# Normalisation tail reworked: image 0 centred while the inverse deviation is computed, its first half stored in quarters, shifts rebuilt from scale and mean

A Trainium2 kernel in raw Bass, reviewed for correctness before it was run.

## The reference

~~~python
import numpy as np
import jax
import jax.numpy as jnp
def _softmax(x, axis=-1):
    return jax.nn.softmax(x, axis=axis)
def _gelu(x):
    return jax.nn.gelu(x, approximate=True)
def _silu(x):
    return jax.nn.silu(x)
def _sigmoid(x):
    return jax.nn.sigmoid(x)
def _layernorm(x, axis=-1, eps=1e-05):
    m = jnp.mean(x, axis=axis, keepdims=True)
    v = jnp.var(x, axis=axis, keepdims=True)
    return (x - m) / jnp.sqrt(v + eps)
def _scatter_add(tgt, idx, src, axis=0):
    return tgt.at[idx].add(src)
def _segment_sum(src, seg, n):
    return jax.ops.segment_sum(src, seg, n)
kernel_name = 'mk_conv_seq_d2_conv_nchw256_r2_9fb0ec'
def setup_inputs(seed: int=0):
    np.random.seed(seed)
    _w = jnp.asarray
    def _rec_inputs():
        import jax
        import jax.numpy as jnp
        _gk = jax.random.key(seed)
        x = 7.22e-05 + 1 * jax.random.normal(jax.random.fold_in(_gk, 1), (8, 128, 32, 32), jnp.float32)
        return x
    x = _rec_inputs()
    def _L0_conv_setup():
        import jax, jax.numpy as jnp
        import numpy as np
        C = 128
        C_BAR = C // 8
        key = jax.random.key(seed)
        ks = jax.random.split(key, 8)
        B, H, W = (8, 32, 32)
        s = lambda fan_in: 1.0 / np.sqrt(fan_in)
        x = jax.random.normal(ks[0], (B, C, H, W), dtype=jnp.float32)
        Wf = jax.random.normal(ks[1], (C_BAR, C), dtype=jnp.float32) * s(C)
        bf = jax.random.normal(ks[2], (C_BAR,), dtype=jnp.float32) * 0.01
        Wg = jax.random.normal(ks[3], (C_BAR, C), dtype=jnp.float32) * s(C)
        bg = jax.random.normal(ks[4], (C_BAR,), dtype=jnp.float32) * 0.01
        Wh = jax.random.normal(ks[5], (C, C), dtype=jnp.float32) * s(C)
        bh = jax.random.normal(ks[6], (C,), dtype=jnp.float32) * 0.01
        gamma = jnp.full((1,), 0.5, dtype=jnp.float32)
        return {'x': x, 'Wf': Wf, 'bf': bf, 'Wg': Wg, 'bg': bg, 'Wh': Wh, 'bh': bh, 'gamma': gamma}
    _L0_conv_all = _L0_conv_setup()
    _L0_conv_in = {k: v for k, v in _L0_conv_all.items() if k in ('Wf', 'bf', 'Wg', 'bg', 'Wh', 'bh', 'gamma')}
    del _L0_conv_all
    def _L1_conv_setup():
        import jax, jax.numpy as jnp
        import numpy as np
        NUM_GROUPS = 32
        NUM_FEATURES = 128
        EPS = 1e-05
        key = jax.random.key(seed)
        x = jax.random.normal(key, (32, NUM_FEATURES, 32, 32), dtype=jnp.float32)
        gamma = jnp.ones((NUM_FEATURES,), jnp.float32)
        beta = jnp.zeros((NUM_FEATURES,), jnp.float32)
        return {'x': x, 'gamma': gamma, 'beta': beta}
    _L1_conv_all = _L1_conv_setup()
    _L1_conv_in = {k: v for k, v in _L1_conv_all.items() if k in ('gamma', 'beta')}
    del _L1_conv_all
    return {'x': x, 'L0_conv_Wf': _L0_conv_in['Wf'], 'L0_conv_bf': _L0_conv_in['bf'], 'L0_conv_Wg': _L0_conv_in['Wg'], 'L0_conv_bg': _L0_conv_in['bg'], 'L0_conv_Wh': _L0_conv_in['Wh'], 'L0_conv_bh': _L0_conv_in['bh'], 'L0_conv_gamma': _L0_conv_in['gamma'], 'L1_conv_gamma': _L1_conv_in['gamma'], 'L1_conv_beta': _L1_conv_in['beta']}
def reference(x, L0_conv_Wf, L0_conv_bf, L0_conv_Wg, L0_conv_bg, L0_conv_Wh, L0_conv_bh, L0_conv_gamma, L1_conv_gamma, L1_conv_beta):
    import jax
    import jax.numpy as jnp
    def _L0_conv_ref(x, Wf, bf, Wg, bg, Wh, bh, gamma):
        import jax, jax.numpy as jnp
        import numpy as np
        C = 128
        C_BAR = C // 8
        B, Cc, H, W = x.shape
        N = H * W
        xf = x.reshape(B, Cc, N)
        x_f = jnp.einsum('oc,bcn->bon', Wf, xf) + bf[None, :, None]
        x_g = jnp.einsum('oc,bcn->bon', Wg, xf) + bg[None, :, None]
        x_h = jnp.einsum('oc,bcn->bon', Wh, xf) + bh[None, :, None]
        s = jnp.einsum('bci,bcj->bij', x_f, x_g)
        beta = jax.nn.softmax(s, axis=-1)
        o = jnp.einsum('bci,bij->bcj', x_h, beta).reshape(B, Cc, H, W)
        return x + gamma[0] * o
    def _L1_conv_ref(x, gamma, beta):
        import jax, jax.numpy as jnp
        import numpy as np
        NUM_GROUPS = 32
        NUM_FEATURES = 128
        EPS = 1e-05
        B, C, H, W = x.shape
        k = NUM_FEATURES // NUM_GROUPS
        x_flat = x.reshape(B, C, H * W)
        nrm = jnp.linalg.norm(x_flat, axis=2, keepdims=True)
        x_n = x_flat / jnp.maximum(nrm, 1e-12)
        cos = jnp.einsum('bcn,bdn->cd', x_n, x_n) / B
        _, idx = jax.lax.top_k(-jnp.abs(cos).T, k)
        s = x.sum(axis=(2, 3))
        sq = (x * x).sum(axis=(2, 3))
        gs = s + s[:, idx[:, 1:]].sum(axis=-1)
        gsq = sq + sq[:, idx[:, 1:]].sum(axis=-1)
        N = k * H * W
        mean = gs / N
        var = gsq / N - mean * mean
        inv = jax.lax.rsqrt(var + EPS)
        x_hat = (x - mean[:, :, None, None]) * inv[:, :, None, None]
        return gamma[None, :, None, None] * x_hat + beta[None, :, None, None]
    def _gn(v, G=32, eps=1e-05):
        B_, C_, H_, W_ = v.shape
        g = v.reshape(B_, G, C_ // G, H_, W_)
        m = jnp.mean(g, axis=(2, 3, 4), keepdims=True)
        s = jnp.var(g, axis=(2, 3, 4), keepdims=True)
        return ((g - m) / jnp.sqrt(s + eps)).reshape(v.shape)
    def _ln_c(v, eps=1e-06):
        m = jnp.mean(v, axis=1, keepdims=True)
        s = jnp.var(v, axis=1, keepdims=True)
        return (v - m) / jnp.sqrt(s + eps)
    def _ln_t(v, eps=1e-05):
        m = jnp.mean(v, axis=-1, keepdims=True)
        s = jnp.var(v, axis=-1, keepdims=True)
        return (v - m) / jnp.sqrt(s + eps)
    def _to_tokens(v):
        B_, C_, H_, W_ = v.shape
        return v.reshape(B_, C_, H_ * W_).transpose(0, 2, 1)
    def _from_tokens(t, like):
        B_, C_, H_, W_ = like.shape
        return t.transpose(0, 2, 1).reshape(B_, C_, H_, W_)
    x = _L0_conv_ref(x, L0_conv_Wf, L0_conv_bf, L0_conv_Wg, L0_conv_bg, L0_conv_Wh, L0_conv_bh, L0_conv_gamma)
    x = _L1_conv_ref(x, L1_conv_gamma, L1_conv_beta)
    return x
_drawn_inputs = setup_inputs
def setup_inputs(seed=0):
    import zlib
    import numpy as np
    out = dict(_drawn_inputs(seed))
    spreads = {'L1_conv_gamma': (1.0, 0.2), 'L1_conv_beta': (0.0, 0.1)}
    factors = {'L0_conv_bf': 5.102, 'L0_conv_bg': 8.0, 'L0_conv_bh': 3.777}
    for name, (base, spread) in spreads.items():
        noise = np.random.default_rng([zlib.crc32(name.encode()), seed]).standard_normal(out[name].shape)
        drawn = base * np.exp(spread * noise) if base else spread * noise
        out[name] = jnp.asarray(drawn.astype(out[name].dtype))
    for name, factor in factors.items():
        out[name] = (out[name] * factor).astype(out[name].dtype)
    return out
~~~

## The kernel before

This version passed the check below.

~~~python
from contextlib import ExitStack
import numpy as np
import concourse.bass as bass
from concourse import mybir
F32 = mybir.dt.float32
F32R = mybir.dt.float32r
BF16 = mybir.dt.bfloat16
U32 = mybir.dt.uint32
ALU = mybir.AluOpType
ACT = mybir.ActivationFunctionType
AX_X = mybir.AxisListType.X
P = 128
BANK = 512
AHEAD = 4
PROBS = 6
PARTS = 5
PARTNERS = 3
NORM_FLOOR = 1e-12
GN_EPS = 1e-5
WARM_UPS = 8
WFG, BFG, NMASK, GAMMA, GNG, GNB, WHT = 0, 128, 129, 130, 131, 132, 133
BH, IDENT, IOTA, WIDE = WHT + 128, WHT + 256, WHT + 384, WHT + 512
WHOLE_FIRST = (0, 1, 2, 3, 4, 5, 6, 7)
WHOLE_LATER = (1, 4)
WHOLE_LAST = (1, 3, 5, 6)
SCORED_FIRST = (3, 5, 6, 7, 9, 10, 11, 12)
def build(nc, x, wide, out):
    B, C, N = x.shape
    T = N // P
    H = N // BANK
    KP = 4 * 16
    TH = T // H
    L = B - 1
    TILES = T * B
    assert C == P and H == 2 and T == 8 and B >= 3
    def is_split(n):
        return n % T not in (WHOLE_FIRST if n < T else WHOLE_LATER if n < T * L else WHOLE_LAST)
    SPLIT_TILES = [n for n in range(TILES) if is_split(n)]
    split_at = {n: i for i, n in enumerate(SPLIT_TILES)}
    def scored_by(n):
        return SCORED_FIRST[max(n, 0)] if n < T else min(n + AHEAD + 1, TILES)
    def handled(n, lag):
        if n < T:
            return range(scored_by(n - 1), scored_by(n))
        return range(scored_by(max(n - 1 - lag, T - 1)), scored_by(max(n - lag, T - 1)))
    def due(n, first, later):
        def through(k):
            return min(k + (first if k < T else later) + 1, TILES)
        return range(through(n - 1), through(n))
    with ExitStack() as ctx:
        def sb(name, shape, dt=F32):
            return ctx.enter_context(nc.sbuf_tensor(name, shape, dt))
        def ps(name, shape):
            return ctx.enter_context(nc.psum_tensor(name, shape, F32))
        def sem(name):
            return ctx.enter_context(nc.semaphore(name))
        xy = sb("xy", [P, B, N])
        wd = sb("wd", [P, WIDE])
        warm = sb("warm", [P, BANK], BF16)
        low_bias = sb("low_bias", [P, 1])
        fg_neg = sb("fg_neg", [P, N], F32R)
        fg_parts = [sb(f"fg_parts{i}", [P, N], F32R) for i in range(2)]
        g_rows = [sb(f"g_rows{i}", [P, N], F32R) for i in range(2)]
        values = [sb(f"values{i}", [P, T, P]) for i in range(2)]
        probs = [sb(f"probs{i}", [P, N]) for i in range(PROBS)]
        vnorm = [sb(f"vnorm{i}", [P, P]) for i in range(T)]
        probs_high = [sb(f"probs_high{i}", [P, N], F32R) for i in range(PARTS)]
        probs_low = [sb(f"probs_low{i}", [P, N], F32R) for i in range(PARTS)]
        v_high = [sb(f"v_high{i}", [P, P], F32R) for i in range(T)]
        v_low = [sb(f"v_low{i}", [P, P], F32R) for i in range(T)]
        nmax = sb("nmax", [P, T])
        rsum = sb("rsum", [P, T])
        rinv = sb("rinv", [P, T])
        v_sums = sb("v_sums", [P, T])
        squares = sb("squares", [P, N])
        yT = sb("yT", [P, T, 2 * P], F32R)
        gram_high = sb("gram_high", [P, P])
        gram_rows = sb("gram_rows", [P, P])
        sums = sb("sums", [P, H, B])
        last_sq = sb("last_sq", [P, H])
        stats = sb("stats", [P, 2 * B])
        nsq = sb("nsq", [P, B])
        rnorm = sb("rnorm", [P, B])
        mhalf = sb("mhalf", [P, B])
        cos = sb("cos", [P, P])
        half_cos = sb("half_cos", [P, P])
        others = sb("others", [P, P])
        y_turned = sb("y_turned", [P, T, P])
        nabs = sb("nabs", [P, P])
        top = sb("top", [P, 8])
        top_at = sb("top_at", [P, 8], U32)
        partner = sb("partner", [P, PARTNERS, P], BF16)
        ident_b = sb("ident_b", [P, P], BF16)
        memberT = sb("memberT", [P, P])
        shares = sb("shares", [P, 2 * B])
        mean = sb("mean", [P, B])
        msq = sb("msq", [P, B])
        var = sb("var", [P, B])
        inv = sb("inv", [P, B])
        scl = sb("scl", [P, B])
        msc = sb("msc", [P, B])
        minv = sb("minv", [P, B])
        shf = sb("shf", [P, B])
        s_ps = [ps(f"s_ps{i}", [P, N]) for i in range(2)]
        o_ps = ps("o_ps", [P, N])
        w_ps = ps("w_ps", [P, N])
        head_in = [sem("head_in0"), sem("head_in1")]
        x_in = [None] + [sem(f"x_in{b}") for b in range(1, B)]
        table_in = sem("table_in")
        wfg_in = sem("wfg_in")
        const_in = sem("const_in")
        warm_set = sem("warm_set")
        halves_set = sem("halves_set")
        zeros_set = sem("zeros_set")
        bias_ready = sem("bias_ready")
        fg_proj = sem("fg_proj")
        neg_ready = sem("neg_ready")
        parts_ready = sem("parts_ready")
        g_head = sem("g_head")
        g_moved = [sem("g_moved0"), sem("g_moved1")]
        v_proj = sem("v_proj")
        v_ready = sem("v_ready")
        scores = sem("scores")
        max_ready = sem("max_ready")
        exp_done = sem("exp_done")
        rinv_ready = sem("rinv_ready")
        high_ready = sem("high_ready")
        low_ready = sem("low_ready")
        vh_ready = sem("vh_ready")
        vl_ready = sem("vl_ready")
        vn_ready = sem("vn_ready")
        first_half = sem("first_half")
        attended = sem("attended")
        y_ready = sem("y_ready")
        sq_ready = sem("sq_ready")
        sq_last = sem("sq_last")
        sums_ready = sem("sums_ready")
        nsq_ready = sem("nsq_ready")
        rnorm_ready = sem("rnorm_ready")
        yT_made = sem("yT_made")
        yT_high = sem("yT_high")
        yT_ready = sem("yT_ready")
        gram_made = sem("gram_made")
        gram_half = sem("gram_half")
        gram_scaled = sem("gram_scaled")
        gram_turned = sem("gram_turned")
        gram_added = sem("gram_added")
        half_turned = sem("half_turned")
        others_added = sem("others_added")
        turned_in = [sem("turned_in0"), sem("turned_in1")]
        tail = sem("tail")
        ident_ready = sem("ident_ready")
        partners_ready = sem("partners_ready")
        member_T = sem("member_T")
        memberT_ready = sem("memberT_ready")
        mom_made = sem("mom_made")
        var_ready = sem("var_ready")
        inv_ready = sem("inv_ready")
        scale_ready = sem("scale_ready")
        shift_ready = sem("shift_ready")
        v_out = sem("v_out")
        a_head = sem("a_head")
        a_out = sem("a_out")
        stored = sem("stored")
        ident = wd[:, IDENT:IDENT + P]
        halves = [slice(h * BANK, (h + 1) * BANK) for h in range(H)]
        f_rows, g_part_rows = slice(0, KP), slice(KP, P)
        ACT_IMAGES = [b for b in range(B) if b % 3 == 2]
        VEC_IMAGES = [b for b in range(1, B) if b % 3 != 2]
        GROUPS = [slice(0, 1), slice(1, 3), slice(3, B)]
        def shifts_for(b):
            return next(n for n, g in enumerate(GROUPS) if b < g.stop) + 1
        block = ctx.enter_context(nc.Block())
        @block.sync
        def _(sp):
            for h in range(H):
                sp.dma_start(xy[:, 0, halves[h]], x[0][:, halves[h]]).then_inc(head_in[h], 16)
            for b in range(1, B):
                if b == 2:
                    sp.wait_ge(const_in, 16)
                sp.dma_start(xy[:, b, :], x[b]).then_inc(x_in[b], 16)
            for b in range(1, B):
                for h in range(H):
                    sp.wait_ge(parts_ready, H * b + h + 1)
                    sp.dma_start(g_rows[b % 2][f_rows, halves[h]].bitcast(F32),
                                 fg_parts[b % 2][g_part_rows, halves[h]].bitcast(F32)).then_inc(g_moved[h], 16)
            sp.wait_ge(v_out, 1)
            sp.dma_start(out[0][:, halves[0]], xy[:, 0, halves[0]]).then_inc(stored, 16)
            sp.wait_ge(a_head, 1)
            sp.dma_start(out[0][:, halves[1]], xy[:, 0, halves[1]]).then_inc(stored, 16)
            for n, b in enumerate(VEC_IMAGES):
                sp.wait_ge(v_out, n + 2)
                sp.dma_start(out[b], xy[:, b, :]).then_inc(stored, 16)
            sp.wait_ge(stored, 16 * (B + 1))
        @block.gpsimd
        def _(pool):
            nc.gpsimd.memset(mhalf[:, :], -0.5).then_inc(halves_set, 1)
            pool.wait_ge(halves_set, 1)
            for i in range(2):
                nc.gpsimd.memset(g_rows[i][g_part_rows, :].bitcast(F32), 0.0).then_inc(zeros_set, 1)
            pool.wait_ge(zeros_set, 2)
            def low_part(n):
                i = split_at[n]
                pool.wait_ge(high_ready, i + 1)
                nc.gpsimd.tensor_tensor(probs_low[i % PARTS][:, :], probs[n % PROBS][:, :],
                                        probs_high[i % PARTS][:, :].bitcast(F32),
                                        ALU.subtract).then_inc(low_ready, 1)
            def invert_norm(b):
                if b < L:
                    pool.wait_ge(sq_ready, b + 1)
                    nc.gpsimd.tensor_scalar(nsq[:, b:b + 1], stats[:, b + B:b + B + 1], NORM_FLOOR ** 2, None,
                                            ALU.max).then_inc(nsq_ready, 1)
                else:
                    pool.wait_ge(sq_ready, B)
                    pool.wait_ge(sq_last, 1)
                    nc.gpsimd.tensor_scalar(nsq[:, L:B], last_sq[:, 0:1], last_sq[:, 1:2], NORM_FLOOR ** 2,
                                            ALU.add, ALU.max).then_inc(nsq_ready, 1)
                pool.wait_ge(nsq_ready, b + 1)
                nc.gpsimd.tensor_tensor(rnorm[:, b:b + 1], nsq[:, b:b + 1], mhalf[:, 0:1],
                                        ALU.pow).then_inc(rnorm_ready, 1)
            def low_values(n):
                t = n % T
                pool.wait_ge(vn_ready, n + 1)
                pool.wait_ge(vh_ready, split_at[n] + 1)
                nc.gpsimd.tensor_tensor(v_low[t][:, :], vnorm[t][:, :], v_high[t][:, :].bitcast(F32),
                                        ALU.subtract).then_inc(vl_ready, 1)
            for b in range(B):
                for t in range(T):
                    slot = T * b + t
                    for n in handled(slot, 3):
                        if is_split(n):
                            low_part(n)
                    for n in due(slot, 2, 1):
                        if is_split(n):
                            low_values(n)
                    if b > 0 and t == 3:
                        invert_norm(b - 1)
            invert_norm(L)
            pool.wait_ge(table_in, 1)
            pool.wait_ge(var_ready, 1)
            for g in GROUPS:
                nc.gpsimd.tensor_tensor(inv[:, g], var[:, g], mhalf[:, g], ALU.pow).then_inc(inv_ready, 1)
        @block.scalar
        def _(act):
            act.dma_start(wd[:, 0:WHT], wide[:, 0:WHT]).then_inc(wfg_in, 16)
            act.dma_start(wd[:, WHT:WIDE], wide[:, WHT:WIDE]).then_inc(const_in, 16)
            act.wait_ge(halves_set, 1)
            nc.scalar.activation(inv[:, 0:1], mhalf[:, 0:1], ACT.Exp).then_inc(table_in, 1)
            def negate_high(b, h):
                act.wait_ge(fg_proj, H * b + h + 1)
                if b > 0:
                    act.wait_ge(parts_ready, H * (b - 1) + h + 1)
                nc.scalar.activation(fg_neg[:, halves[h]], w_ps[:, halves[h]], ACT.Identity,
                                     bias=low_bias[:, 0:1], scale=wd[:, NMASK:NMASK + 1]).then_inc(neg_ready, 1)
            def exp(n):
                act.wait_ge(max_ready, n + 1)
                if n >= PROBS:
                    act.wait_ge(attended, n - PROBS + 1)
                nc.scalar.activation(probs[n % PROBS][:, :], s_ps[n % 2][:, :], ACT.Exp,
                                     bias=nmax[:, n % T:n % T + 1],
                                     accum_out=rsum[:, n % T:n % T + 1]).then_inc(exp_done, 1)
            def high_part(n):
                i = split_at[n]
                act.wait_ge(exp_done, n + 1)
                if i >= PARTS:
                    act.wait_ge(attended, SPLIT_TILES[i - PARTS] + 1)
                nc.scalar.activation(probs_high[i % PARTS][:, :], probs[n % PROBS][:, :],
                                     ACT.Copy).then_inc(high_ready, 1)
            def high_values(n):
                b, t = divmod(n, T)
                act.wait_ge(rinv_ready, n + 1)
                act.wait_ge(v_ready, H * b + t // TH + 1)
                if b > 0:
                    act.wait_ge(attended, n - T + 1)
                nc.scalar.activation(v_high[t][:, :], values[b % 2][:, t, :], ACT.Copy,
                                     scale=rinv[:, t:t + 1]).then_inc(vh_ready, 1)
            act.wait_ge(wfg_in, 16)
            act.wait_ge(bias_ready, 1)
            for h in range(H):
                negate_high(0, h)
            for n in range(SCORED_FIRST[0]):
                exp(n)
            for b in range(B):
                for t in range(T):
                    slot = T * b + t
                    for n in handled(slot, 1):
                        exp(n)
                        if b == 0 and is_split(n):
                            high_part(n)
                    if b > 0:
                        for n in handled(slot, 2):
                            if is_split(n):
                                high_part(n)
                    for n in due(slot, 2, 2):
                        if is_split(n):
                            high_values(n)
                    if b == 0 and t == 0:
                        negate_high(1, 0)
                    if b == 0 and t == 1:
                        negate_high(1, 1)
                    if t == 7 and b + 2 < B:
                        negate_high(b + 2, 0)
                    if t == 0 and 0 < b < L:
                        negate_high(b + 1, 1)
                    if t == 2 and b > 0:
                        act.wait_ge(y_ready, H * b)
                        nc.scalar.activation(squares[:, :], xy[:, b - 1, :], ACT.Square,
                                             accum_out=stats[:, b - 1 + B:b + B]).then_inc(sq_ready, 1)
                    if t == 4 and b > 0:
                        act.wait_ge(yT_made, b)
                        nc.scalar.activation(yT[:, :, 0:P], w_ps[:, :].rearrange("p (t c) -> p t c", c=P),
                                             ACT.Copy).then_inc(yT_high, 1)
            act.wait_ge(y_ready, H * L + 1)
            nc.scalar.activation(squares[:, halves[0]], xy[:, L, halves[0]], ACT.Square,
                                 accum_out=last_sq[:, 0:1]).then_inc(sq_ready, 1)
            act.wait_ge(yT_made, L + 1)
            nc.scalar.activation(y_turned[:, 0:TH, :], s_ps[0][:, halves[0]].rearrange("p (t c) -> p t c", c=P),
                                 ACT.Copy).then_inc(turned_in[0], 1)
            act.wait_ge(shift_ready, 1)
            nc.scalar.activation(xy[:, 0, halves[1]], xy[:, 0, halves[1]], ACT.Identity, bias=shf[:, 0:1],
                                 scale=scl[:, 0:1]).then_inc(a_head, 1)
            for n, b in enumerate(ACT_IMAGES):
                act.wait_ge(shift_ready, shifts_for(b))
                nc.scalar.activation(xy[:, b, :], xy[:, b, :], ACT.Identity, bias=shf[:, b:b + 1],
                                     scale=scl[:, b:b + 1]).then_inc(a_out, 1)
                act.wait_ge(a_out, n + 1)
                act.dma_start(out[b], xy[:, b, :]).then_inc(stored, 16)
        @block.vector
        def _(dve):
            def row_max(n):
                dve.wait_ge(scores, n + 1)
                nc.vector.reduce_max(nmax[:, n % T:n % T + 1], s_ps[n % 2][:, :], AX_X,
                                     negate=True).then_inc(max_ready, 1)
            def invert_sum(n):
                dve.wait_ge(exp_done, n + 1)
                nc.vector.reciprocal(rinv[:, n % T:n % T + 1], rsum[:, n % T:n % T + 1]).then_inc(rinv_ready, 1)
            def scale_values(n):
                b, t = divmod(n, T)
                dve.wait_ge(rinv_ready, n + 1)
                dve.wait_ge(v_ready, H * b + t // TH + 1)
                if b > 0:
                    dve.wait_ge(attended, n - T + 1)
                nc.vector.tensor_scalar(vnorm[t][:, :], values[b % 2][:, t, :], rinv[:, t:t + 1], 0.0,
                                        ALU.mult, ALU.add, accum_out=v_sums[:, t:t + 1]).then_inc(vn_ready, 1)
            def parts(to, rows, h, done):
                nc.vector.scalar_tensor_tensor(to, w_ps[rows, halves[h]], wd[rows, BFG:BFG + 1],
                                               fg_neg[rows, halves[h]].bitcast(F32), ALU.add,
                                               ALU.add).then_inc(done, 1)
            def make_parts(b, h):
                dve.wait_ge(neg_ready, H * b + h + 1)
                parts(fg_parts[b % 2][:, halves[h]], slice(0, P), h, parts_ready)
            def add_value_bias(b, h, source):
                dve.wait_ge(v_proj, H * b + h + 1)
                bias = wd[:, BH:BH + P].rearrange("p (a c) -> p a c", a=1).to_broadcast([P, TH, P])
                nc.vector.tensor_tensor(values[b % 2][:, h * TH:(h + 1) * TH, :],
                                        source[:, halves[h]].rearrange("p (t c) -> p t c", c=P),
                                        bias, ALU.add).then_inc(v_ready, 1)
            def residual(b, h):
                nc.vector.scalar_tensor_tensor(xy[:, b, halves[h]], o_ps[:, halves[h]], wd[:, GAMMA:GAMMA + 1],
                                               xy[:, b, halves[h]], ALU.mult, ALU.add,
                                               accum_out=sums[:, h, b:b + 1]).then_inc(y_ready, 1)
            def low_part(tiles, source):
                nc.vector.tensor_tensor(yT[:, tiles, P:2 * P], source.rearrange("p (t c) -> p t c", c=P),
                                        yT[:, tiles, 0:P].bitcast(F32), ALU.subtract).then_inc(yT_ready, 1)
            def scale_gram(b, product):
                dve.wait_ge(gram_made, b + 1)
                dve.wait_ge(rnorm_ready, b + 1)
                nc.vector.tensor_scalar(gram_high[:, :], product[:, 0:P], rnorm[:, b:b + 1], 0.5,
                                        ALU.mult, ALU.mult).then_inc(gram_half, 1)
                dve.wait_ge(gram_half, b + 1)
                nc.vector.scalar_tensor_tensor(gram_rows[:, :], product[:, P:2 * P], rnorm[:, b:b + 1],
                                               gram_high[:, :], ALU.mult, ALU.add).then_inc(gram_scaled, 1)
            def add_gram(b, turned):
                dve.wait_ge(gram_turned, b + 1)
                dve.wait_ge(gram_added, b + 1)
                nc.vector.scalar_tensor_tensor(half_cos[:, :], turned, rnorm[:, b:b + 1], half_cos[:, :],
                                               ALU.mult, ALU.add).then_inc(gram_added, 1)
            nc.vector.memset(warm[:, :], 0.0).then_inc(warm_set, 1)
            nc.vector.memset(half_cos[:, :], 0.0).then_inc(gram_added, 1)
            dve.wait_ge(wfg_in, 16)
            nc.vector.tensor_tensor(low_bias[:, :], wd[:, BFG:BFG + 1], wd[:, NMASK:NMASK + 1],
                                    ALU.mult).then_inc(bias_ready, 1)
            for h in range(H):
                dve.wait_ge(neg_ready, h + 1)
                parts(g_rows[0][f_rows, halves[h]], g_part_rows, h, g_head)
                if h == 0:
                    make_parts(0, 0)
            dve.wait_ge(const_in, 16)
            add_value_bias(0, 0, o_ps)
            row_max(0)
            add_value_bias(0, 1, o_ps)
            row_max(1)
            invert_sum(0)
            make_parts(0, 1)
            row_max(2)
            scale_values(0)
            invert_sum(1)
            scale_values(1)
            nc.vector.tensor_copy(ident_b[:, :], ident).then_inc(ident_ready, 1)
            for b in range(B):
                for t in range(T):
                    slot = T * b + t
                    if t == 0 and b > 0:
                        dve.wait_ge(attended, T * b)
                        for h in range(H):
                            residual(b - 1, h)
                    if t == 1 and b < L:
                        make_parts(b + 1, 0)
                    if t == 2 and b == 0:
                        make_parts(1, 1)
                    if t in (2, 3) and 0 < b < L:
                        add_value_bias(b + 1, t - 2, w_ps)
                    if t in (3, 4) and b == 0:
                        add_value_bias(1, t - 3, w_ps)
                    if t == 5 and b > 0:
                        dve.wait_ge(yT_high, b)
                        for h in range(H):
                            low_part(slice(h * TH, (h + 1) * TH), w_ps[:, halves[h]])
                    if t == 6 and b > 0:
                        scale_gram(b - 1, w_ps)
                    if t == 7 and b > 0:
                        add_gram(b - 1, w_ps[:, BANK:BANK + P])
                    for n in handled(slot, 0):
                        row_max(n)
                    if t == 1 and 0 < b < L:
                        make_parts(b + 1, 1)
                    for n in due(slot, 2, 3):
                        invert_sum(n)
                    for n in due(slot, 2, 2):
                        scale_values(n)
            for h in range(H):
                if h == 0:
                    dve.wait_ge(first_half, 1)
                else:
                    dve.wait_ge(attended, TILES)
                residual(L, h)
            dve.wait_ge(y_ready, H * B)
            nc.vector.scalar_tensor_tensor(squares[:, halves[1]], xy[:, L, halves[1]], 1.0, xy[:, L, halves[1]],
                                           ALU.mult, ALU.mult, accum_out=last_sq[:, 1:2]).then_inc(sq_last, 1)
            dve.wait_ge(yT_made, L + 2)
            nc.vector.tensor_copy(y_turned[:, TH:T, :],
                                  s_ps[1][:, halves[0]].rearrange("p (t c) -> p t c", c=P)).then_inc(turned_in[1], 1)
            dve.wait_ge(gram_added, B)
            dve.wait_ge(half_turned, 1)
            nc.vector.tensor_tensor(others[:, :], w_ps[:, 0:P], half_cos[:, :], ALU.add).then_inc(others_added, 1)
            dve.wait_ge(sq_ready, B)
            dve.wait_ge(sq_last, 1)
            nc.vector.tensor_tensor(stats[:, 2 * B - 1:2 * B], last_sq[:, 0:1], last_sq[:, 1:2],
                                    ALU.add).then_inc(sums_ready, 1)
            dve.wait_ge(y_ready, H * B)
            nc.vector.tensor_tensor(stats[:, 0:B], sums[:, 0, :], sums[:, 1, :], ALU.add).then_inc(sums_ready, 1)
            dve.wait_ge(gram_made, B)
            dve.wait_ge(rnorm_ready, B)
            nc.vector.tensor_scalar(gram_rows[:, :], o_ps[:, 0:P], rnorm[:, L:B], None,
                                    ALU.mult).then_inc(gram_scaled, 1)
            steps = [0]
            def step(instruction):
                steps[0] += 1
                instruction.then_inc(tail, 1)
                dve.wait_ge(tail, steps[0])
            dve.wait_ge(gram_turned, B)
            dve.wait_ge(others_added, 1)
            step(nc.vector.scalar_tensor_tensor(cos[:, :], o_ps[:, BANK:BANK + P], rnorm[:, L:B], others[:, :],
                                                ALU.mult, ALU.add))
            step(nc.vector.scalar_tensor_tensor(nabs[:, :], cos[:, :], -1.0, cos[:, :], ALU.mult, ALU.min))
            step(nc.vector.max(top[:, :], nabs[:, :]))
            step(nc.vector.max_index(top_at[:, :], top[:, :], nabs[:, :]))
            iota = wd[:, IOTA:IOTA + P].rearrange("p (a c) -> p a c", a=1).to_broadcast([P, PARTNERS, P])
            at = top_at[:, 1:PARTNERS + 1].rearrange("p (k a) -> p k a", a=1).to_broadcast([P, PARTNERS, P])
            nc.vector.tensor_tensor(partner[:, :, :], iota, at, ALU.is_equal).then_inc(partners_ready, 1)
            dve.wait_ge(sums_ready, 2)
            nc.vector.tensor_scalar(shares[:, :], stats[:, :], 1.0 / ((PARTNERS + 1) * N), None,
                                    ALU.mult).then_inc(sums_ready, 1)
            dve.wait_ge(member_T, 1)
            nc.vector.tensor_copy(memberT[:, :], w_ps[:, 0:P]).then_inc(memberT_ready, 1)
            dve.wait_ge(mom_made, 1)
            step(nc.vector.tensor_copy(mean[:, :], o_ps[:, 0:B]))
            step(nc.vector.tensor_tensor(msq[:, :], mean[:, :], mean[:, :], ALU.mult))
            nc.vector.scalar_tensor_tensor(var[:, :], o_ps[:, B:2 * B], GN_EPS, msq[:, :], ALU.add,
                                           ALU.subtract).then_inc(var_ready, 1)
            step(nc.vector.tensor_scalar(msc[:, :], mean[:, :], wd[:, GNG:GNG + 1], -1.0, ALU.mult, ALU.mult))
            for n, g in enumerate(GROUPS):
                dve.wait_ge(inv_ready, n + 1)
                nc.vector.tensor_scalar(scl[:, g], inv[:, g], wd[:, GNG:GNG + 1], None,
                                        ALU.mult).then_inc(scale_ready, 1)
                if n == 0:
                    nc.vector.tensor_scalar(shf[:, g], msc[:, g], inv[:, g], wd[:, GNB:GNB + 1], ALU.mult,
                                            ALU.add).then_inc(shift_ready, 1)
                else:
                    step(nc.vector.tensor_tensor(minv[:, g], inv[:, g], msc[:, g], ALU.mult))
                    nc.vector.tensor_scalar(shf[:, g], minv[:, g], wd[:, GNB:GNB + 1], None,
                                            ALU.add).then_inc(shift_ready, 1)
                dve.wait_ge(scale_ready, n + 1)
                dve.wait_ge(shift_ready, n + 1)
                if n == 0:
                    nc.vector.tensor_scalar(xy[:, 0, halves[0]], xy[:, 0, halves[0]], scl[:, 0:1], shf[:, 0:1],
                                            ALU.mult, ALU.add).then_inc(v_out, 1)
                for b in VEC_IMAGES:
                    if shifts_for(b) == n + 1:
                        nc.vector.tensor_scalar(xy[:, b, :], xy[:, b, :], scl[:, b:b + 1], shf[:, b:b + 1],
                                                ALU.mult, ALU.add).then_inc(v_out, 1)
        @block.tensor
        def _(pe):
            def keep_warm(to):
                for _ in range(WARM_UPS):
                    nc.tensor.matmul(to[:, halves[0]], warm[:, 0:P], warm[:, :], start=True, stop=True)
            def project_fg(b, h):
                nc.tensor.matmul(w_ps[:, halves[h]], wd[:, WFG:WFG + P], xy[:, b, halves[h]],
                                 start=True, stop=True).then_inc(fg_proj, 1)
            def project_values(b, to, h):
                for t in range(h * TH, (h + 1) * TH):
                    last = nc.tensor.matmul(to[:, t * P:(t + 1) * P], xy[:, b, t * P:(t + 1) * P],
                                            wd[:, WHT:WHT + P], start=True, stop=True)
                last.then_inc(v_proj, 1)
            def score(n):
                b, t = divmod(n, T)
                if n >= 2:
                    pe.wait_ge(exp_done, n - 1)
                if t == 0 and b > 0:
                    pe.wait_ge(g_moved[0], 16 * b)
                    pe.wait_ge(g_moved[1], 16 * b)
                if t % TH == 0:
                    pe.wait_ge(parts_ready, H * b + t // TH + 1)
                for h in halves:
                    last = nc.tensor.matmul(s_ps[n % 2][:, h], fg_parts[b % 2][:, t * P:(t + 1) * P],
                                            g_rows[b % 2][:, h], start=True, stop=True)
                last.then_inc(scores, 1)
            def attend(n):
                b, t = divmod(n, T)
                if is_split(n):
                    i = split_at[n]
                    pe.wait_ge(vl_ready, i + 1)
                    pe.wait_ge(low_ready, i + 1)
                    high, low = probs_high[i % PARTS], probs_low[i % PARTS]
                    products = [(v_high[t], high), (v_low[t], high), (v_high[t], low)]
                else:
                    pe.wait_ge(vn_ready, n + 1)
                    products = [(vnorm[t], probs[n % PROBS])]
                for h in range(H):
                    if t == 0 and b > 0:
                        pe.wait_ge(y_ready, H * (b - 1) + h + 1)
                    for k, (weights, rows) in enumerate(products):
                        last = nc.tensor.matmul(o_ps[:, halves[h]], weights[:, :], rows[:, halves[h]],
                                                start=(t == 0 and k == 0),
                                                stop=(t == T - 1 and k == len(products) - 1))
                    if h == 0 and n == TILES - 1:
                        last.then_inc(first_half, 1)
                last.then_inc(attended, 1)
            def transposes(source, to, tiles, first=0):
                for t in tiles:
                    last = nc.tensor.transpose(to[:, (t - first) * P:(t - first + 1) * P],
                                               source[:, t * P:(t + 1) * P], ident)
                return last
            def gram(to, tiles):
                for t in tiles:
                    last = nc.tensor.matmul(to[:, 0:2 * P], yT[:, t, 0:P], yT[:, t, :], start=(t == 0),
                                            stop=(t == T - 1))
                return last
            def turn_gram(b, to):
                pe.wait_ge(gram_scaled, b + 1)
                nc.tensor.transpose(to, gram_rows[:, :], ident).then_inc(gram_turned, 1)
            def next_fg(b, h):
                pe.wait_ge(x_in[b], 16)
                if b == 1:
                    pe.wait_ge(parts_ready, h + 1)
                    pe.wait_ge(g_head, h + 1)
                elif b == 2:
                    pe.wait_ge(v_ready, H + h + 1)
                elif h == 0:
                    pe.wait_ge(gram_scaled, b - 2)
                else:
                    pe.wait_ge(gram_added, b - 1)
                project_fg(b, h)
            def turn_y(b):
                if b < L:
                    pe.wait_ge(v_ready, H * (b + 2))
                else:
                    pe.wait_ge(gram_added, b)
                transposes(xy[:, b - 1, :], w_ps, range(T)).then_inc(yT_made, 1)
            def next_values(b, h):
                pe.wait_ge(parts_ready, H * b + h + 1)
                project_values(b, w_ps, h)
            pe.wait_ge(warm_set, 1)
            keep_warm(o_ps)
            pe.wait_ge(wfg_in, 16)
            for h in range(H):
                pe.wait_ge(head_in[h], 16)
                project_fg(0, h)
            pe.wait_ge(const_in, 16)
            for h in range(H):
                project_values(0, o_ps, h)
            pe.wait_ge(zeros_set, 2)
            pe.wait_ge(g_head, H)
            for n in range(SCORED_FIRST[0]):
                score(n)
            pe.wait_ge(v_ready, H)
            for b in range(B):
                for t in range(T):
                    slot = T * b + t
                    for n in handled(slot, 0):
                        score(n)
                    if b == 0 and t < 2:
                        next_fg(1, t)
                    if t == 7 and b + 2 < B:
                        next_fg(b + 2, 0)
                    if t == 0 and 0 < b < L:
                        next_fg(b + 1, 1)
                    attend(slot)
                    if t in (1, 2) and 0 < b < L:
                        next_values(b + 1, t - 1)
                    if t in (2, 3) and b == 0:
                        next_values(1, t - 2)
                    if t == 3 and b > 0:
                        turn_y(b)
                    if t == 5 and b > 0:
                        pe.wait_ge(yT_ready, H * b)
                        gram(w_ps, range(T)).then_inc(gram_made, 1)
                    if t == 6 and b > 0:
                        turn_gram(b - 1, w_ps[:, BANK:BANK + P])
            pe.wait_ge(gram_added, B)
            nc.tensor.transpose(w_ps[:, 0:P], half_cos[:, :], ident).then_inc(half_turned, 1)
            for h in range(H):
                pe.wait_ge(y_ready, H * L + 1 + h)
                transposes(xy[:, L, :], s_ps[h], range(h * TH, (h + 1) * TH), first=h * TH).then_inc(yT_made, 1)
            for t in range(T):
                if t % TH == 0:
                    pe.wait_ge(turned_in[t // TH], 1)
                last = nc.tensor.matmul(o_ps[:, 0:P], y_turned[:, t, :], y_turned[:, t, :], start=(t == 0),
                                        stop=(t == T - 1))
            last.then_inc(gram_made, 1)
            turn_gram(L, o_ps[:, BANK:BANK + P])
            pe.wait_ge(others_added, 1)
            pe.wait_ge(ident_ready, 1)
            nc.tensor.matmul(w_ps[:, 0:P], ident_b[:, :], ident_b[:, :], start=True, stop=False)
            pe.wait_ge(partners_ready, 1)
            for k in range(PARTNERS):
                last = nc.tensor.matmul(w_ps[:, 0:P], partner[:, k, :], ident_b[:, :], start=False,
                                        stop=(k == PARTNERS - 1))
            last.then_inc(member_T, 1)
            pe.wait_ge(memberT_ready, 1)
            pe.wait_ge(sums_ready, 3)
            nc.tensor.matmul(o_ps[:, 0:2 * B], memberT[:, :], shares[:, :], start=True, stop=True).then_inc(mom_made, 1)
def kernel(x, L0_conv_Wf, L0_conv_bf, L0_conv_Wg, L0_conv_bg, L0_conv_Wh, L0_conv_bh, L0_conv_gamma,
           L1_conv_gamma, L1_conv_beta):
    import concourse.bacc as bacc
    from concourse.bass_utils import run_bass_kernel_spmd
    f32 = np.float32
    a = {k: np.asarray(v) for k, v in locals().items() if k.startswith(("x", "L"))}
    B, C, Hh, Ww = a["x"].shape
    CB = a["L0_conv_Wf"].shape[0]
    wide = np.zeros((P, WIDE), f32)
    wide[:, WFG:WFG + P] = np.concatenate([a["L0_conv_Wf"].T] * 4 + [a["L0_conv_Wg"].T] * 4, axis=1)
    wide[:, WHT:WHT + P] = a["L0_conv_Wh"].T
    wide[:, BH:BH + P] = a["L0_conv_bh"][None, :]
    wide[:, IDENT:IDENT + P] = np.eye(P, dtype=f32)
    wide[:, IOTA:IOTA + P] = np.arange(P, dtype=f32)[None, :]
    wide[:, BFG] = np.concatenate([a["L0_conv_bf"]] * 4 + [a["L0_conv_bg"]] * 4)
    low = np.repeat(np.array([0, 1, 0, 1, 0, 0, 1, 1], f32), CB)
    wide[:, NMASK] = np.where(low > 0, f32(-1), f32(0))
    wide[:, GAMMA] = a["L0_conv_gamma"][0]
    wide[:, GNG] = a["L1_conv_gamma"]
    wide[:, GNB] = a["L1_conv_beta"]
    arrays = {"x_dram": np.ascontiguousarray(a["x"].reshape(B, C, Hh * Ww)), "wide_dram": wide}
    nc = bacc.Bacc("TRN2", target_bir_lowering=False, num_devices=1)
    args = [nc.dram_tensor(k, v.shape, F32, kind="ExternalInput").ap() for k, v in arrays.items()]
    args.append(nc.dram_tensor("out_dram", (B, C, Hh * Ww), F32, kind="ExternalOutput").ap())
    build(nc, *args)
    r = run_bass_kernel_spmd(nc, [arrays], core_ids=[0])
    return r.results[0]["out_dram"].reshape(B, C, Hh, Ww)
~~~

## The change

The change shortens the tail after the group moments are known. As soon as the mean exists, VectorE centres the first half of image 0 in two quarters and ScalarE centres the second half, while GpSimd still computes the inverse deviation. When `inv` arrives, one multiply-add finishes each piece and each quarter is stored at once. For the other images the shift is now computed as `-scl * mean + beta`, so `msc` is no longer needed.

~~~diff
--- before.py
+++ after.py
@@ -93,13 +93,13 @@
         ident_b = sb("ident_b", [P, P], BF16)
         memberT = sb("memberT", [P, P])
         shares = sb("shares", [P, 2 * B])
         mean = sb("mean", [P, B])
+        neg_mean = sb("neg_mean", [P, 1])
         msq = sb("msq", [P, B])
         var = sb("var", [P, B])
         inv = sb("inv", [P, B])
         scl = sb("scl", [P, B])
-        msc = sb("msc", [P, B])
         minv = sb("minv", [P, B])
         shf = sb("shf", [P, B])
         s_ps = [ps(f"s_ps{i}", [P, N]) for i in range(2)]
         o_ps = ps("o_ps", [P, N])
@@ -153,8 +153,13 @@
         partners_ready = sem("partners_ready")
         member_T = sem("member_T")
         memberT_ready = sem("memberT_ready")
         mom_made = sem("mom_made")
+        mean_ready = sem("mean_ready")
+        less_mean = sem("less_mean")
+        centred = sem("centred")
+        a_centred = sem("a_centred")
+        minv_ready = sem("minv_ready")
         var_ready = sem("var_ready")
         inv_ready = sem("inv_ready")
         scale_ready = sem("scale_ready")
         shift_ready = sem("shift_ready")
@@ -163,14 +168,15 @@
         a_out = sem("a_out")
         stored = sem("stored")
         ident = wd[:, IDENT:IDENT + P]
         halves = [slice(h * BANK, (h + 1) * BANK) for h in range(H)]
+        quarters = [slice(q * BANK // 2, (q + 1) * BANK // 2) for q in range(2)]
         f_rows, g_part_rows = slice(0, KP), slice(KP, P)
         ACT_IMAGES = [b for b in range(B) if b % 3 == 2]
         VEC_IMAGES = [b for b in range(1, B) if b % 3 != 2]
         GROUPS = [slice(0, 1), slice(1, 3), slice(3, B)]
         def shifts_for(b):
-            return next(n for n, g in enumerate(GROUPS) if b < g.stop) + 1
+            return next(n for n, g in enumerate(GROUPS) if b < g.stop)
         block = ctx.enter_context(nc.Block())
         @block.sync
         def _(sp):
             for h in range(H):
@@ -183,16 +189,17 @@
                 for h in range(H):
                     sp.wait_ge(parts_ready, H * b + h + 1)
                     sp.dma_start(g_rows[b % 2][f_rows, halves[h]].bitcast(F32),
                                  fg_parts[b % 2][g_part_rows, halves[h]].bitcast(F32)).then_inc(g_moved[h], 16)
-            sp.wait_ge(v_out, 1)
-            sp.dma_start(out[0][:, halves[0]], xy[:, 0, halves[0]]).then_inc(stored, 16)
+            for q in range(2):
+                sp.wait_ge(v_out, q + 1)
+                sp.dma_start(out[0][:, quarters[q]], xy[:, 0, quarters[q]]).then_inc(stored, 16)
             sp.wait_ge(a_head, 1)
             sp.dma_start(out[0][:, halves[1]], xy[:, 0, halves[1]]).then_inc(stored, 16)
             for n, b in enumerate(VEC_IMAGES):
-                sp.wait_ge(v_out, n + 2)
+                sp.wait_ge(v_out, n + 3)
                 sp.dma_start(out[b], xy[:, b, :]).then_inc(stored, 16)
-            sp.wait_ge(stored, 16 * (B + 1))
+            sp.wait_ge(stored, 16 * (B + 2))
         @block.gpsimd
         def _(pool):
             nc.gpsimd.memset(mhalf[:, :], -0.5).then_inc(halves_set, 1)
             pool.wait_ge(halves_set, 1)
@@ -315,10 +322,16 @@
                                  accum_out=last_sq[:, 0:1]).then_inc(sq_ready, 1)
             act.wait_ge(yT_made, L + 1)
             nc.scalar.activation(y_turned[:, 0:TH, :], s_ps[0][:, halves[0]].rearrange("p (t c) -> p t c", c=P),
                                  ACT.Copy).then_inc(turned_in[0], 1)
-            act.wait_ge(shift_ready, 1)
-            nc.scalar.activation(xy[:, 0, halves[1]], xy[:, 0, halves[1]], ACT.Identity, bias=shf[:, 0:1],
+            act.wait_ge(mean_ready, 1)
+            nc.scalar.activation(neg_mean[:, :], mean[:, 0:1], ACT.Copy, scale=-1.0).then_inc(less_mean, 1)
+            act.wait_ge(less_mean, 1)
+            nc.scalar.activation(xy[:, 0, halves[1]], xy[:, 0, halves[1]], ACT.Identity,
+                                 bias=neg_mean[:, 0:1]).then_inc(a_centred, 1)
+            act.wait_ge(a_centred, 1)
+            act.wait_ge(scale_ready, 1)
+            nc.scalar.activation(xy[:, 0, halves[1]], xy[:, 0, halves[1]], ACT.Identity, bias=wd[:, GNB:GNB + 1],
                                  scale=scl[:, 0:1]).then_inc(a_head, 1)
             for n, b in enumerate(ACT_IMAGES):
                 act.wait_ge(shift_ready, shifts_for(b))
                 nc.scalar.activation(xy[:, b, :], xy[:, b, :], ACT.Identity, bias=shf[:, b:b + 1],
@@ -473,31 +486,37 @@
                                     ALU.mult).then_inc(sums_ready, 1)
             dve.wait_ge(member_T, 1)
             nc.vector.tensor_copy(memberT[:, :], w_ps[:, 0:P]).then_inc(memberT_ready, 1)
             dve.wait_ge(mom_made, 1)
-            step(nc.vector.tensor_copy(mean[:, :], o_ps[:, 0:B]))
+            nc.vector.tensor_copy(mean[:, :], o_ps[:, 0:B]).then_inc(mean_ready, 1)
+            dve.wait_ge(mean_ready, 1)
             step(nc.vector.tensor_tensor(msq[:, :], mean[:, :], mean[:, :], ALU.mult))
             nc.vector.scalar_tensor_tensor(var[:, :], o_ps[:, B:2 * B], GN_EPS, msq[:, :], ALU.add,
                                            ALU.subtract).then_inc(var_ready, 1)
-            step(nc.vector.tensor_scalar(msc[:, :], mean[:, :], wd[:, GNG:GNG + 1], -1.0, ALU.mult, ALU.mult))
+            for q in range(2):
+                nc.vector.tensor_scalar(xy[:, 0, quarters[q]], xy[:, 0, quarters[q]], mean[:, 0:1],
+                                        wd[:, GNG:GNG + 1], ALU.subtract, ALU.mult).then_inc(centred, 1)
             for n, g in enumerate(GROUPS):
                 dve.wait_ge(inv_ready, n + 1)
+                if n == 0:
+                    for q in range(2):
+                        dve.wait_ge(centred, q + 1)
+                        nc.vector.tensor_scalar(xy[:, 0, quarters[q]], xy[:, 0, quarters[q]], inv[:, 0:1],
+                                                wd[:, GNB:GNB + 1], ALU.mult, ALU.add).then_inc(v_out, 1)
+                        if q == 0:
+                            nc.vector.tensor_scalar(scl[:, g], inv[:, g], wd[:, GNG:GNG + 1], None,
+                                                    ALU.mult).then_inc(scale_ready, 1)
+                    continue
                 nc.vector.tensor_scalar(scl[:, g], inv[:, g], wd[:, GNG:GNG + 1], None,
                                         ALU.mult).then_inc(scale_ready, 1)
-                if n == 0:
-                    nc.vector.tensor_scalar(shf[:, g], msc[:, g], inv[:, g], wd[:, GNB:GNB + 1], ALU.mult,
-                                            ALU.add).then_inc(shift_ready, 1)
-                else:
-                    step(nc.vector.tensor_tensor(minv[:, g], inv[:, g], msc[:, g], ALU.mult))
-                    nc.vector.tensor_scalar(shf[:, g], minv[:, g], wd[:, GNB:GNB + 1], None,
-                                            ALU.add).then_inc(shift_ready, 1)
                 dve.wait_ge(scale_ready, n + 1)
-                dve.wait_ge(shift_ready, n + 1)
-                if n == 0:
-                    nc.vector.tensor_scalar(xy[:, 0, halves[0]], xy[:, 0, halves[0]], scl[:, 0:1], shf[:, 0:1],
-                                            ALU.mult, ALU.add).then_inc(v_out, 1)
+                nc.vector.tensor_tensor(minv[:, g], scl[:, g], mean[:, g], ALU.mult).then_inc(minv_ready, 1)
+                dve.wait_ge(minv_ready, n)
+                nc.vector.tensor_scalar(shf[:, g], minv[:, g], -1.0, wd[:, GNB:GNB + 1], ALU.mult,
+                                        ALU.add).then_inc(shift_ready, 1)
+                dve.wait_ge(shift_ready, n)
                 for b in VEC_IMAGES:
-                    if shifts_for(b) == n + 1:
+                    if shifts_for(b) == n:
                         nc.vector.tensor_scalar(xy[:, b, :], xy[:, b, :], scl[:, b:b + 1], shf[:, b:b + 1],
                                                 ALU.mult, ALU.add).then_inc(v_out, 1)
         @block.tensor
         def _(pe):
~~~

## The check

The check is the build for the chip, then a run in the instruction-level simulator with its race detector on. The run must end, and the outputs must be finite and agree with the reference within bounds. The ways it can end:

A. it passes
B. a data race: two accesses to the same memory (SBUF, PSUM or DRAM) that nothing orders, a PSUM bank conflict among them
C. a semaphore race: a wait that different increments can meet, or an increment or clear that is not ordered with a wait and can change what the wait sees
D. deadlock or hang: instructions wait on each other for ever, whether the build finds the cycle, the simulator stops, or the run times out
E. NaN or inf turns up in an output or on the way
F. wrong values: finite, but they differ from the reference by more than the check allows
G. a read of memory that was never written or still holds another tile's data, or an access out of bounds
H. the build refuses the kernel: no space, an operand or instruction that the hardware rules do not allow, or a check of the builder such as low-precision accumulation
I. the chip stops the program with an error

## The review, before the run

The change touches only the code after `mom_made`, so the review follows that tail with B = 8.

**Image 0, first half (VectorE).** `quarters` is columns 0:256 and 256:512, exactly `halves[0]`. Each quarter is centred with `ALU.subtract, ALU.mult` on `mean` and GNG, then finished with `inv` and GNB. The result is (x − mean)·gamma·inv + beta, which is correct. The Trainium skill ("VectorE: DVE Perf Modes") says queue order alone does not make a same-engine read-after-write safe. Here `dve.wait_ge(centred, q + 1)` stands before each finishing step, and `dve.wait_ge(mean_ready, 1)` covers `mean`. The earlier readers of `xy[:, 0, :]` since the residual are the ScalarE Square and the PE transposes. They are behind VectorE's waits on `sq_ready` at B and `yT_made` at L + 2.

**Image 0, second half (ScalarE).** This is the place that deserves the least trust, because the in-place write now starts at `mean_ready` instead of `shift_ready`.
- Residual writes: VectorE waits `y_ready` at H * B before it produces `mean`, so they are done.
- The old Square read: ordered by `sq_ready`, which VectorE waits on before `mean_ready`.
- The PE transposes: ScalarE itself waits `yT_made` at L + 1.
- `neg_mean` is written and then waited on through `less_mean`. The centred data is waited on through `a_centred`.
- `scl[:, 0:1]` is covered by `scale_ready` at 1, whose first increment is the group 0 instruction.
- GNB is column 132, inside `wd[:, 0:WHT]`, and ScalarE has waited `wfg_in`.

VectorE works on columns 0:512 and ScalarE on 512:1024, so they do not overlap.

**Groups 1 and 2.** `shifts_for` now returns the group index: 1 for images 1 and 2, and 2 for images 3 to 7.
- `scale_ready` reaches 1, 2, 3. VectorE waits n + 1 = 2, 3.
- `minv_ready` and `shift_ready` reach 1, 2. The waits are n = 1, 2.
- ScalarE images 2 and 5 wait `shift_ready` at 1 and 2. Their `scl` columns are complete by then, because VectorE waited `scale_ready` first.
- The shift is −1·(scl·mean) + beta, which has the right sign.
- Group slices of `scl`, `minv`, `shf` and `inv` are disjoint, so GpSimd writing `inv[:, 1:3]` does not meet VectorE reading `inv[:, 0:1]`.

**Stores.** `VEC_IMAGES` is [1, 3, 4, 6, 7]. `v_out` reaches 2 + 5 = 7, in VectorE order. SP waits 1, 2 and then n + 3 = 3 to 7. SP issues 2 quarters, 1 half and 5 images, and ScalarE issues 2, so 10 stores give 160 = 16 * (B + 2). `stored` is only waited on at its total, so sharing it among transfers in flight is harmless.

**Deadlock.** VectorE sends `var_ready` before it waits on `inv_ready`, and its centring waits on no other engine. GpSimd needs `var_ready` and the early `table_in`. ScalarE needs `mean_ready`, then `scale_ready`, then `shift_ready`, and nothing in the tail waits for it except SP through `a_head` and `stored`. There is no cycle. `step` keeps its own count, so dropping some calls leaves `tail` consistent.

**PSUM.** After `mom_made` only VectorE reads `o_ps`, for `mean` and `var`. PE issues nothing after that matmul and ScalarE reads only SBUF, so no bank is shared.

**Build.** No reference to `msc` is left. `neg_mean` is smaller than what was removed, and five more semaphores bring the total to about 72. The paired pointer scalars are all fp32, so they share a dtype, as the Trainium skill ("DVE: scalar operands, raw-bit mode, write accounting and state across instructions") requires. The `shf` instruction has an immediate first and a pointer second. The old code had the reverse order, and nothing shown forbids this one. `ACT.Copy` with an immediate scale and `ACT.Identity` with a pointer bias are ordinary forms.

**Numerics and initialisation.** Partner selection and moments are untouched. Centring first only changes rounding. `neg_mean`, `minv` and every used column of `shf` are written before they are read; `shf[:, 0]` is no longer written and no longer read.

Chances: A 94%, B 2%, C 0.5%, D 0.5%, E 0.3%, F 1%, G 0.5%, H 1%, I 0.2%.

Forecast: A

## The result

The version passed the check. It also gave the right result on a Trainium2 chip.

## An earlier try

An earlier version of this change failed with a data race:

~~~text
PsumBankConflict: PSUM bank conflict (core 0): Activation READ(o_ps) and the earlier DVE READ(o_ps) both use PSUM bank 4, partitions 0-31, and nothing orders them: the earlier instruction is DVE instruction #295 and engine Activation is only synchronized with DVE instructions through #294. Two engines may not access one 2048-byte PSUM bank within the same 32-partition quadrant at the same time, reads included and whether or not their bytes overlap (here partitions 0-127 on DVE and 0-127 on Activation): the bank is one single-ported RAM per partition and the hardware does not arbitrate. On trn2 the NEFF runs to completion and NRT reports TRAINIUM_NC_ERROR_TYPE_PSUM_COLLISION (NRT_EXEC_COMPLETED_WITH_ERR, code 1004), a colliding read can return corrupted data and a colliding Activation or DVE write is mostly dropped; measured for every pairing of a PE write, an Activation read or write and a DVE read or write in one block, clean across quadrants and across banks. Order the two with a semaphore wait, or put them on different banks. (neuron-cc's scheduler fences such pairs, in a pass concourse does not run; Tile serializes the accesses to each PSUM bank.)
[cut]
~~~

From that version to this one:

~~~diff
--- before.py
+++ after.py
@@ -154,6 +154,7 @@
         member_T = sem("member_T")
         memberT_ready = sem("memberT_ready")
         mom_made = sem("mom_made")
+        mean_ready = sem("mean_ready")
         less_mean = sem("less_mean")
         centred = sem("centred")
         a_centred = sem("a_centred")
@@ -322,8 +323,8 @@
             act.wait_ge(yT_made, L + 1)
             nc.scalar.activation(y_turned[:, 0:TH, :], s_ps[0][:, halves[0]].rearrange("p (t c) -> p t c", c=P),
                                  ACT.Copy).then_inc(turned_in[0], 1)
-            act.wait_ge(mom_made, 1)
-            nc.scalar.activation(neg_mean[:, :], o_ps[:, 0:1], ACT.Copy, scale=-1.0).then_inc(less_mean, 1)
+            act.wait_ge(mean_ready, 1)
+            nc.scalar.activation(neg_mean[:, :], mean[:, 0:1], ACT.Copy, scale=-1.0).then_inc(less_mean, 1)
             act.wait_ge(less_mean, 1)
             nc.scalar.activation(xy[:, 0, halves[1]], xy[:, 0, halves[1]], ACT.Identity,
                                  bias=neg_mean[:, 0:1]).then_inc(a_centred, 1)
@@ -486,7 +487,8 @@
             dve.wait_ge(member_T, 1)
             nc.vector.tensor_copy(memberT[:, :], w_ps[:, 0:P]).then_inc(memberT_ready, 1)
             dve.wait_ge(mom_made, 1)
-            step(nc.vector.tensor_copy(mean[:, :], o_ps[:, 0:B]))
+            nc.vector.tensor_copy(mean[:, :], o_ps[:, 0:B]).then_inc(mean_ready, 1)
+            dve.wait_ge(mean_ready, 1)
             step(nc.vector.tensor_tensor(msq[:, :], mean[:, :], mean[:, :], ALU.mult))
             nc.vector.scalar_tensor_tensor(var[:, :], o_ps[:, B:2 * B], GN_EPS, msq[:, :], ALU.add,
                                            ALU.subtract).then_inc(var_ready, 1)
~~~

## Which parts matter

Each of these was run through the same check:

- the change without its part at lines 187 to 188 (from `sp.wait_ge(v_out, 1)`) of the kernel before: failed with a data race ("RaceCondition: Single-core race (core 0) / READ(xy) without proper synchronization with prior op WRITE(xy) which is DVE instruction #302, but this READ is only synchronized with DVE instructions through #300. The current op is SDMA packets on HWDGE queue of SP (qSPDynamicHW) engines 0,1,2,3,4,5,6,7,8,9,10,11,12,13,14,15 (#23 on engine 0). / Prior Instruction I-1637 : DVE TensorScalarPtr wait:S[centred]>=2 out=[dt.float32@xy_set+256:[[8192, 128], [1, 256]]] in=[dt.float32@xy_set+256:[[8192, 128], [1, 256]], dt.float32@inv_set:[[8, 128], [1, 1]], dt.float3")
- the change without its part at lines 192 to 320 (from `sp.wait_ge(v_out, n + 2)`) of the kernel before: read memory that it had not written, or went out of bounds ("RuntimeError: Attempt to read data for sbuf tensor shf (id: 89) accessed memory that's uninitialized")

## Why

**PSUM bank of the moments.** The earlier try decides this place. There ScalarE waited `act.wait_ge(mom_made, 1)` and read `o_ps[:, 0:1]` itself. VectorE, behind the same semaphore, was copying `o_ps[:, 0:B]` into `mean`.

The tool named DVE instruction #295 as the earlier reader, and ScalarE was synchronised only through #294. In code order #294 fits the `memberT` copy that PE waited on before the moments matmul, and #295 fits the `mean` copy. Two reads with nothing between them were enough.

In this version only VectorE reads `o_ps` after `mom_made`. ScalarE waits `act.wait_ge(mean_ready, 1)` and builds `neg_mean` from SBUF: `mean[:, 0:1], ACT.Copy, scale=-1.0`. The later `var` read of `o_ps` therefore has no partner on another engine either.

**Quarters against stores.** VectorE now finishes columns 0:256 and 256:512 with two increments of `v_out`. SP waits `sp.wait_ge(v_out, q + 1)` and stores only `quarters[q]`.

With the old store left in, one wait at 1 covered all of `halves[0]`. The run raced against the write at `xy_set+256`, DVE #302, while SP was synchronised only through #300. Counting on from `mean` at #295 gives `msq` 296, `var` 297, the two centring quarters 298 and 299, the first finished quarter 300, `scl` 301 and the second finished quarter 302. The numbers agree.

**The shift of image 0.** The group loop does `continue` for n == 0, so `shf[:, 0]` is never written. With the old ScalarE line still using `bias=shf[:, 0:1]`, the run stopped on an uninitialised read of `shf`. The new code uses `wd[:, GNB:GNB + 1]` as bias on data already centred, with `scl[:, 0:1]` as scale. That run also left out the new SP counts, so it does not judge those separately.

**In-place second half.** ScalarE writes `xy[:, 0, halves[1]]` twice. `less_mean` orders the bias, `a_centred` orders the second pass, and `scale_ready` orders the scale. Its waits on `yT_made` and `mean_ready` put the transposes, the residuals and the old Square read earlier. Dropping `act.wait_ge(a_centred, 1)` would let the second pass read data still being written (not run).

**Counts.** `shift_ready` now reaches 2, not 3, the new `minv_ready` reaches 2, and `shifts_for` lost its `+ 1` to match. Had the `+ 1` stayed, image 5 on ScalarE would wait for 3, which never comes (not run). `v_out` reaches 7 and SP's last wait on it is n + 3 = 7. The ten stores give 160 = `16 * (B + 2)`.

**Numerics.** The pieces of image 0 compute (x − mean)·gamma·inv + beta. The others use a shift of beta − scl·mean. Only the rounding differs from before.

The evidence does not say how much time is saved. It also does not test the waits one by one.

## On a chip

The run on a Trainium2 chip gave the right result, as stated above. The Trainium skill ("PSUM — Partial Sum Buffer") says the hardware does not arbitrate a bank between engines, so a run on silicon shows only the timings it met; the ordering rests on the code keeping ScalarE off `o_ps`. Nothing shown gives the time gained.

## The review in hindsight

The forecast was right. The deciding step was the PSUM line: "After `mom_made` only VectorE reads `o_ps`, for `mean` and `var`." That is exactly what separates this version from the earlier try.

The `v_out` count against SP's waits and the remark that `shf[:, 0]` is "no longer written and no longer read" match the two runs with a part left out. Each of those runs fails once the matching consumer is old again.

The review put the least trust in the in-place write of `xy[:, 0, halves[1]]`. The runs with a known failure point at the bank of `o_ps`, the quarter stores and `shf`; none of them took out a wait of that in-place write alone, so they do not show whether that order of risk was right.

One remark is loose. "The old code had the reverse order" fits the removed `msc` instruction, which had a pointer first and `-1.0` second. The old `shf` instructions used two pointers, or a pointer and `None`. The build accepted the new form, so nothing turned on it.

## What to carry to other kernels

When a second engine starts to use a value fresh in PSUM, check who else reads or writes that bank with nothing ordering the two, since two reads conflict as well. One way out is to let one engine copy it to SBUF and have the other wait on that copy and read SBUF, not the bank. When one producer is split into pieces, check that each consumer waits for its own piece, and when a producer is dropped for one index, search for every reader of that index.
